# A change to a kernel

A Trainium2 kernel in raw Bass. Each change is traced through the code before it is run; then its result is given, and at the end why.

## The inputs

From the reference program:

~~~python
kernel_name = 'mk_adaln_ffn_d2_seqx_r4_a31d63'
~~~

The reference program's inputs, by name, type and shape:

~~~text
x: float32 [32, 64, 1024]
itok_B_0_15: int32 [32]
L0_cond_weights: float32 [16, 64, 64]
L0_ffn_w12: float32 [2048, 1024]
L0_ffn_b12: float32 [2048]
L0_ffn_w3: float32 [1024, 1024]
L0_ffn_b3: float32 [1024]
L1_cond_W: float32 [1024, 1024]
L1_cond_lora_A: float32 [16, 1024, 16]
L1_cond_lora_B: float32 [16, 16, 1024]
L1_ffn_W_org: float32 [1024, 1024]
L1_ffn_lora_down: float32 [8, 1024, 64]
L1_ffn_lora_up: float32 [8, 64, 1024]
L1_ffn_lora_keys: float32 [8, 128]
L1_ffn_Wq: float32 [128, 1024]
~~~

## The kernel

This version passes the check below. Parts that the changes do not touch are left out, as marked.

~~~python
from contextlib import ExitStack
import concourse.bass as bass
from concourse import mybir
from concourse.alu_op_type import AluOpType as ALU
F32 = mybir.dt.float32
F32R = mybir.dt.float32r
I32 = mybir.dt.int32
ACT = mybir.ActivationFunctionType
AX_X = mybir.AxisListType.X
P = 128
B, S, D = 32, 64, 1024
K = D // P
HALVES = 2
TOK = B * S // HALVES
TN = 512
TILES = TOK // TN
BT = TN // S
BH = TOK // S
PAIRS = BH // 2
RANK = 16
E, ER = 8, 64
KE = E * ER // P
NCOND = 16
KEY = 128
SCORE_SCALE = 1.0 / (S * KEY ** 0.5)
PRODUCTS = 7
IN_X = (0, 2, 3, 4)
TO_BLOCK = (0, 0, 2, 3, 1, 3, 2)
W11, W12, W21, W22, WE = range(5)
W_OF = (W11, W21, WE, W11, W22, W12, W21)
KINDS = ("up0", "up1", "down", "lin", "expin", "base", "expup")
STAGES = [(h, kind) for h in range(HALVES) for kind in KINDS]
NSTAGE = len(STAGES)
NPAIR = {"expup": 2}
NGROUP = {"expin": 2}
LAST = NSTAGE * PRODUCTS - 1
def np_of(s):
    return NPAIR.get(STAGES[s][1], 4)
def ng_of(s):
    return NGROUP.get(STAGES[s][1], 4)
def stage_of(h, kind):
    return h * len(KINDS) + KINDS.index(kind)
def phase_of(h, kind, i):
    return stage_of(h, kind) * PRODUCTS + i
def groups_of(s, j):
    n = ng_of(s) // 2
    return range(j * n, (j + 1) * n)
def act_first(n):
    s, i = divmod(n, PRODUCTS)
    kind = STAGES[s][1]
    if kind in ("up0", "up1"):
        if i in (0, 2, 3):
            return [("snap", n, 0)] if i != 2 else [("snap", n, 0)] + [("silu", n - 1, g) for g in groups_of(s, 1)]
    if kind in ("lin", "expin") and i in (0, 2, 3, 4):
        return [("snap", n, 0)]
    return []
def act_second(n):
    s, i = divmod(n, PRODUCTS)
    kind = STAGES[s][1]
    if kind in ("up0", "up1"):
# ... lines 61 to 66 left out
    if kind in ("lin", "expin") and i in (0, 2, 3, 4):
        return [("snap", n, 1)]
    return []
def dve_part(n, j):
    s, i = divmod(n, PRODUCTS)
    kind = STAGES[s][1]
    if kind in ("up0", "up1"):
        if i in (1, 5, 6):
            return [("add", n, j)]
        return [("gate", n, g) for g in groups_of(s, j)] if i == 4 else []
    if kind == "down":
        return [("add", n, j)] if i in (0, 2, 3) else [("addb", n, g) for g in groups_of(s, j)]
    if kind in ("lin", "expin"):
        return [("add", n, j)] if i in (1, 5, 6) else []
    return [("add", n, j)]
def dve_post(n):
    s, i = divmod(n, PRODUCTS)
    kind = STAGES[s][1]
    if kind in ("up0", "up1") and i == 6:
        return [("gate", n, g) for g in range(ng_of(s))]
    if kind == "expin":
        return {4: [("scale", n, 0)], 5: [("scale", n, 1)], 6: [("scale", n, 3), ("scale", n, 2)]}.get(i, [])
    return []
GROUP_AT, SNAP_AT, SUM_AT = {}, {}, {}
# ... lines 91 to 97 left out
def group_end(n):
    return GROUP_AT[n, ng_of(n // PRODUCTS) - 1]
def t_at(n, j):
    return 2 * n + j + 1
S_ORDER = {"S1": 1, "S2": 2, "S4": 3, "S3": 4}
def s_at(s, name):
    return 4 * s + S_ORDER[name]
T_ORDER = ("T1", "T2", "T3", "T4")
def tmade_at(s, name, j):
    k = T_ORDER.index(name)
    return 8 * s + (2 * j + k + 1 if k < 2 else 5 + 2 * (k - 2) + j)
def build(nc, x_pairs, x_t, idx, cond_t, b_upgate, b_down, lora_a, lora_b, keys_t, wq_t,
          w_up0, w_up1, w_down, w_lin, w_expin, w_base, w_expup, out_t):
    w_dram = {"up0": w_up0, "up1": w_up1, "down": w_down, "lin": w_lin, "expin": w_expin,
              "base": w_base, "expup": w_expup}
    with ExitStack() as ctx:
        def sb(name, shape, dt=F32):
            return ctx.enter_context(nc.sbuf_tensor(name, shape, dt))
        def sem(name):
            return ctx.enter_context(nc.semaphore(name))
        r = sb("r", [P, 10, 4 * TN])
        s_hi, s_lo = sb("s_hi", [P, 2, 4 * TN], F32R), sb("s_lo", [P, 2, 4 * TN], F32R)
        t_hi, t_lo = sb("t_hi", [P, 2, 16 * P], F32R), sb("t_lo", [P, 2, 16 * P], F32R)
        w = sb("w", [P, 5, 16 * P])
        st = sb("st", [P, 2, 4 * TN])
        cond_sb = sb("cond_sb", [P, NCOND, S])
        mix = sb("mix", [P, PAIRS, P])
        xr = sb("xr", [P, TILES, TN])
        wq_sb = sb("wq_sb", [P, K * KEY])
        idx_sb = sb("idx_sb", [1, B], I32)
        b_up_sb = sb("b_up_sb", [P, 2 * K])
        b_dn_sb = sb("b_dn_sb", [P, K])
        keys_sb = sb("keys_sb", [P, E])
        mask = sb("mask", [P, BT])
        ident = sb("ident", [BH, BH])
        y_sum = sb("y_sum", [P, K, BH])
        q_sb = sb("q_sb", [P, BH])
        smax, sbias = sb("smax", [BH, 1]), sb("sbias", [BH, 1])
        ssum, sinv = sb("ssum", [BH, 1]), sb("sinv", [BH, 1])
        sexp = sb("sexp", [BH, E])
        coef_rows = sb("coef_rows", [BH, E, ER])
        coef = sb("coef", [P, KE, BH])
        banks = ctx.enter_context(nc.psum_tensor("banks", [P, 8, TN], F32))
        router = banks[:, 7, :]
        lora_b_sb = r[:, 8, :].rearrange("p (t m) -> p t m", t=TILES)
        lora_a_sb = r[:, 9, :].rearrange("p (t k c) -> p t k c", t=TILES, k=K)
        a_raw = xr[:, :, :].rearrange("p t n -> p (t n)")
        idx_loaded = sem("idx_loaded")
        cond_loaded = sem("cond_loaded")
        small_loaded = sem("small_loaded")
        wq_loaded = sem("wq_loaded")
        mix_zeroed = sem("mix_zeroed")
        consts_made = sem("consts_made")
        mix_made = [sem("mix_made0"), sem("mix_made1"), sem("mix_made2")]
        x_loaded = [sem(f"x_loaded{c}") for c in range(4)]
        mixed_full = sem("mixed_full")
        mixed_copied = sem("mixed_copied")
        w_loaded = [sem(f"w_loaded{b}") for b in range(4)]
        t_made = sem("t_made")
        t_hi_done, t_ready = sem("t_hi_done"), sem("t_ready")
        s_made = sem("s_made")
        s_hi_done, s_ready = sem("s_hi_done"), sem("s_ready")
        group_done = sem("group_done")
        snapped, summed = sem("snapped"), sem("summed")
        xres_loaded = [sem(f"xres_loaded{b}") for b in range(4)]
        a_gathered, b_gathered = sem("a_gathered"), sem("b_gathered")
        a_laid = sem("a_laid")
        b_diffed = sem("b_diffed")
        xr_full, xr_ready = sem("xr_full"), sem("xr_ready")
        y_summed = sem("y_summed")
        q_full, q_copied = sem("q_full"), sem("q_copied")
        scores_full = sem("scores_full")
        max_done, bias_done, exp_done = sem("max_done"), sem("bias_done"), sem("exp_done")
        inv_done, rows_done = sem("inv_done"), sem("rows_done")
        coef_full, coef_ready = sem("coef_full"), sem("coef_ready")
        stored = [sem(f"stored{b}") for b in range(4)]
        def first_block(h, own):
            return (0 if h == 0 else 4) if own else (4 if h == 0 else 0)
        def act_blocks(s):
            h, kind = STAGES[s]
            if kind == "expup":
                return [r[:, 8 + b // 2, (b % 2) * 2 * TN:(b % 2 + 1) * 2 * TN] for b in range(4)]
            base = first_block(h, kind in ("up0", "up1", "lin"))
            return [r[:, base + b, :] for b in range(4)]
        def out_blocks(s):
            h, kind = STAGES[s]
            p, q = first_block(h, True), first_block(h, False)
            if kind in ("up0", "up1"):
                sub = int(kind[2])
                return [r[:, q + sub, :], None, r[:, q + 2 + sub, :], r[:, 8, :]]
            if kind == "lin":
                return [r[:, q + b, :] for b in range(4)]
            if kind == "expin":
                return [r[:, 8 + b // 2, (b % 2) * 2 * TN:(b % 2 + 1) * 2 * TN] for b in range(4)]
            return [r[:, p + b, :] for b in range(4)]
        def bank_of(n, g):
            return g if n % PRODUCTS in IN_X else 4 + g
        def half_banks(n, j):
            s = n // PRODUCTS
            g = groups_of(s, j)
            return banks[:, bank_of(n, g[0]):bank_of(n, g[-1]) + 1, :].rearrange("p b m -> p (b m)")
        def half_block(n, j, b=None):
            s, i = divmod(n, PRODUCTS)
            size = ng_of(s) // 2 * TN
            return out_blocks(s)[TO_BLOCK[i] if b is None else b][:, j * size:(j + 1) * size]
        def group_block(n, g, b=None):
            s, i = divmod(n, PRODUCTS)
            return out_blocks(s)[TO_BLOCK[i] if b is None else b][:, g * TN:(g + 1) * TN]
        def t_range(n, j):
            s = n // PRODUCTS
            size = ng_of(s) * np_of(s) * P // 2
            return slice(j * size, (j + 1) * size)
        def s_range(n):
            return slice(0, np_of(n // PRODUCTS) * TN)
        def s_source(n):
            s, i = divmod(n, PRODUCTS)
            a = act_blocks(s)
            return (a[0], a[1], st[:, 1, s_range(n)], st[:, 0, s_range(n)], st[:, 1, s_range(n)],
                    st[:, 0, s_range(n)], a[3])[i]
        def wait_block(eng, s, b):
            h, kind = STAGES[s]
            if kind in ("up0", "up1"):
                eng.wait_ge(mixed_copied, h * PAIRS + (PAIRS // 2 if b < 2 else PAIRS))
            elif kind == "down":
                made = phase_of(h, "up0" if b % 2 == 0 else "up1", 4 if b < 2 else 6)
                eng.wait_ge(summed, SUM_AT["gate", made, 3])
            elif kind == "lin":
                eng.wait_ge(summed, SUM_AT["addb", phase_of(h, "down", (1, 4, 6, 5)[b]), 3])
            elif kind in ("expin", "base"):
                made = phase_of(h, "lin", (1, 4, 6, 5)[b])
                if b == 1:
                    eng.wait_ge(snapped, SNAP_AT["snap", made, 1])
                else:
                    eng.wait_ge(summed, SUM_AT["add", made, 1])
            else:
                eng.wait_ge(summed, SUM_AT["scale", phase_of(h, "expin", (4, 5, 6, 6)[b]), b])
        def wait_taken(eng, n, g):
            s, i = divmod(n, PRODUCTS)
            j = 0 if g in groups_of(s, 0) else 1
            for what in (("snap", n, j),):
                if what in SNAP_AT:
                    eng.wait_ge(snapped, SNAP_AT[what])
            for what in (("add", n, j), ("addb", n, g), ("gate", n, g)):
                if what in SUM_AT and not (what[0] == "gate" and i == 6):
                    eng.wait_ge(summed, SUM_AT[what])
        def make_mixing(eng, copy, half, blocks):
            with eng.Fori(0, PAIRS // 2) as i:
                for parity, j in blocks:
                    rows = slice(j * S, (j + 1) * S)
                    v = eng.value_load(idx_sb[0:1, bass.ds(i * 4 + (half * BH + parity * 2 + j), 1)],
                                       min_val=0, max_val=NCOND - 1)
                    eng.wait_ge(cond_loaded, 32)
                    copy(mix[rows, bass.ds(i * 2 + parity, 1), rows].rearrange("p a m -> p (a m)"),
                         cond_sb[rows, bass.ds(v, 1), :].rearrange("p a m -> p (a m)")).then_inc(
                        mix_made[j * (1 + parity)], 1)
        def sync_engine(sp):
            sp.dma_start(idx_sb[:, :], idx).then_inc(idx_loaded, 16)
            def load_w(s, b):
                n = s * PRODUCTS
                if s > 0:
                    last = {W11: 3, W22: 4, W12: 5, W21: 6}[b]
                    sp.wait_ge(t_ready, t_at(n - PRODUCTS + last, 1))
                if s > 0 and b == W22:
                    sp.wait_ge(t_made, tmade_at(s - 1, "T3", 1))
                sp.dma_start(w[:, b, 0:ng_of(s) * np_of(s) * P], w_dram[STAGES[s][1]][b]).then_inc(w_loaded[b], 16)
            def load_x(h, c):
                if c >= 4:
                    sp.wait_ge(mixed_full, h * PAIRS + c - 3)
                elif h > 0:
                    sp.wait_ge(s_ready, phase_of(h - 1, "expup", 5 if c < 2 else 4) + 1)
                sp.dma_start(st[:, c % 4 // 2, c % 2 * D:(c % 2 + 1) * D], x_pairs[h * PAIRS + c]).then_inc(
                    x_loaded[c % 4], 16)
            def load_xres(h, b):
                up = stage_of(h, "up1")
                if b == 3:
                    sp.wait_ge(s_ready, up * PRODUCTS + 6 + 1)
                else:
                    sp.wait_ge(s_made, s_at(up, "S4" if b == 1 else "S3"))
                m, t = b % 2, b // 2
                src = x_t[m * 4:(m + 1) * 4, :, h * TOK + t * TN:h * TOK + (t + 1) * TN]
                sp.dma_start(r[:, first_block(h, True) + b, :].rearrange("p (k n) -> p k n", n=TN),
                             src.rearrange("k p n -> p k n")).then_inc(xres_loaded[b], 16)
            def gather_a(h, t):
                if h + t > 0:
                    sp.wait_ge(a_laid, h * TILES + t)
                if h > 0 and t == 0:
                    sp.wait_ge(group_done, group_end(phase_of(h - 1, "lin", 6)))
                with sp.Fori(0, BT) as b:
                    v = sp.value_load(idx_sb[0:1, bass.ds(b + (h * BH + t * BT), 1)], min_val=0, max_val=NCOND - 1)
                    sp.dma_start(a_raw[:, bass.ds(b * P, P)], lora_a[v]).then_inc(a_gathered, 16)
            def gather_b(h):
                sp.wait_ge(summed, SUM_AT["gate", phase_of(h, "up1", 6), 3])
                for b in range(BH):
                    v = sp.value_load(idx_sb[0:1, h * BH + b:h * BH + b + 1], min_val=0, max_val=NCOND - 1)
                    rows = slice(b % BT * RANK, (b % BT + 1) * RANK)
                    sp.dma_start(lora_b_sb[rows, b // BT, :], lora_b[v]).then_inc(b_gathered, 16)
            load_x(0, 0)
            load_x(0, 1)
# ... lines 296 to 332 left out
        def pool_engine(pool):
            pool.wait_ge(idx_loaded, 16)
            make_mixing(pool, pool.tensor_copy, 0, [(0, 0), (1, 0)])
            for dst, src in ((b_up_sb, b_upgate), (b_dn_sb, b_down), (keys_sb, keys_t)):
                pool.dma_start(dst[:, :], src).then_inc(small_loaded, 16)
            pool.memset(mask[:, :], 1.0).then_inc(consts_made, 1)
            pool.memset(ident[:, :], 0.0).then_inc(consts_made, 1)
            pool.wait_ge(consts_made, 2)
            pool.affine_select(out=mask[:, :], in_=mask[:, :], compare_op=ALU.is_ge, fill=0.0, base=0,
                               pattern=[[-RANK, BT]], channel_multiplier=1).then_inc(consts_made, 1)
            pool.wait_ge(consts_made, 3)
            pool.affine_select(out=mask[:, :], in_=mask[:, :], compare_op=ALU.is_ge, fill=0.0, base=RANK - 1,
                               pattern=[[RANK, BT]], channel_multiplier=-1).then_inc(consts_made, 1)
            pool.affine_select(out=ident[:, :], in_=ident[:, :], compare_op=ALU.not_equal, fill=1.0, base=0,
                               pattern=[[-1, BH]], channel_multiplier=1).then_inc(consts_made, 1)
            for s in range(NSTAGE):
                h, kind = STAGES[s]
# ... lines 350 to 353 left out
                if kind == "down" and h + 1 < HALVES:
                    pool.wait_ge(mixed_full, (h + 1) * PAIRS)
                    make_mixing(pool, pool.tensor_copy, h + 1, [(0, 0), (1, 0)])
                    pool.wait_ge(mix_made[0], (h + 2) * PAIRS)
                    make_mixing(pool, pool.tensor_copy, h + 1, [(0, 1), (1, 1)])
                    for parity in range(2):
                        pool.wait_ge(mix_made[1 + parity], (h + 2) * (PAIRS // 2))
        def tensor_engine(pe):
            def product(out, n, g, p, start, stop):
                slot, at = n % 2, (g * np_of(n // PRODUCTS) + p) * P
                w_hi, w_lo = t_hi[:, slot, at:at + P], t_lo[:, slot, at:at + P]
                x_hi, x_lo = s_hi[:, slot, p * TN:(p + 1) * TN], s_lo[:, slot, p * TN:(p + 1) * TN]
                pe.matmul(out, w_hi, x_hi, start=start, stop=False, skip_group_check=True)
                pe.matmul(out, w_hi, x_lo, start=False, stop=False, skip_group_check=True)
                return pe.matmul(out, w_lo, x_hi, start=False, stop=stop, skip_group_check=True)
            def wait_bank_free(n, g):
                s, i = divmod(n, PRODUCTS)
                h, kind = STAGES[s]
                if kind == "up0" and i < 2:
                    pe.wait_ge(mixed_copied, h * PAIRS + (5, 7)[i] + g // 2)
                elif kind == "expin" and i == 0 or kind == "base" and i == 0 and g < 2:
                    wait_taken(pe, n - PRODUCTS + 4, g)
                elif i == 0 and kind == "base":
                    wait_taken(pe, n - 2 * PRODUCTS + 4, g)
                elif i == 0:
                    wait_taken(pe, n - PRODUCTS + 4, g)
                elif i == 1 and kind == "lin":
                    wait_taken(pe, n - PRODUCTS + 5, g)
                    if g in (0, 3):
                        pe.wait_ge(xr_ready, h * TILES + (1 if g == 0 else 2))
                elif i == 1 and kind == "base" and g >= 2:
                    wait_taken(pe, n - 2 * PRODUCTS + 5, g)
                    pe.wait_ge(coef_ready, h + 1)
                elif i == 1:
                    wait_taken(pe, n - PRODUCTS + 5, g)
                else:
                    wait_taken(pe, n - {2: 2, 3: 1, 4: 1, 5: 4, 6: 1}[i], g)
            def lora_out(n, g, start, stop):
                i = n % PRODUCTS
                t, col = (1 if i >= 5 else 0), (g if i in (1, 6) else 4 + g) * P
                return pe.matmul(banks[:, bank_of(n, g), :], lora_b_sb[:, t, col:col + P], xr[:, t, :],
                                 start=start, stop=stop, skip_group_check=True)
            def lora_in(h, t, bank):
                s = stage_of(h, "lin")
                pe.wait_ge(a_laid, h * TILES + t + 1)
                wait_taken(pe, s * PRODUCTS - 1, bank - 4)
                for b in (2 * t, 2 * t + 1):
                    wait_block(pe, s, b)
                for k in range(K):
                    x1 = act_blocks(s)[2 * t + k // 4][:, k % 4 * TN:(k % 4 + 1) * TN]
                    last = pe.matmul(banks[:, bank, :], lora_a_sb[:, t, k, :], x1, start=(k == 0), stop=(k == K - 1))
                last.then_inc(xr_full, 1)
            def mixing(h):
                for c in range(PAIRS):
                    bank = 2 * (c % 4)
                    pe.wait_ge(mix_made[0], h * PAIRS + c + 1)
                    pe.wait_ge(mix_made[1 + c % 2], h * (PAIRS // 2) + c // 2 + 1)
                    pe.wait_ge(x_loaded[c % 4], (h * 2 + c // 4 + 1) * 16)
                    if c >= 4:
                        pe.wait_ge(mixed_copied, h * PAIRS + c - 3)
                    elif h > 0:
                        for g in (bank % 4, bank % 4 + 1):
                            wait_taken(pe, phase_of(h - 1, "expup", 4 if bank < 4 else 6), g)
                    out = banks[:, bank:bank + 2, :].rearrange("p a (k m) -> p (a k) m", m=P)
                    x_c = st[:, c % 4 // 2, c % 2 * D:(c % 2 + 1) * D]
                    for k in range(K):
                        last = pe.matmul(out[:, k, :], x_c[:, k * P:(k + 1) * P], mix[:, c, :], start=True, stop=True)
                    last.then_inc(mixed_full, 1)
            def route(h, i):
                if i == 1:
                    pe.wait_ge(wq_loaded, 16)
                    pe.wait_ge(y_summed, (h + 1) * 4)
                    wait_taken(pe, phase_of(h, "lin", 6), 3)
                    for k in range(K):
                        last = pe.matmul(router[:, 0:BH], wq_sb[:, k * P:(k + 1) * P], y_sum[:, k, :],
                                         start=(k == 0), stop=(k == K - 1))
                    last.then_inc(q_full, 1)
                if i == 2:
                    pe.wait_ge(q_copied, h + 1)
                    pe.wait_ge(small_loaded, 48)
                    pe.matmul(router[0:BH, 32:32 + E], q_sb[:, :], keys_sb[:, :],
                              start=True, stop=True).then_inc(scores_full, 1)
                if i == 4:
                    pe.wait_ge(rows_done, h + 1)
                    pe.wait_ge(consts_made, 5)
                    for k in range(KE):
                        rows = coef_rows[:, 2 * k:2 * k + 2, :].rearrange("b e r -> b (e r)")
                        last = pe.matmul(router[:, 64 + k * BH:64 + (k + 1) * BH], rows, ident[:, :],
                                         start=True, stop=True)
                    last.then_inc(coef_full, 1)
            pe.wait_ge(mix_zeroed, 2)
            for n in range(LAST + 1):
                s, i = divmod(n, PRODUCTS)
                h, kind = STAGES[s]
                if kind == "up0" and i == 0:
                    mixing(h)
                if kind == "lin" and i < 2:
                    lora_in(h, i, (4, 7)[i])
                for g in range(ng_of(s)):
                    pe.wait_ge(s_ready, n + 1)
                    pe.wait_ge(t_ready, t_at(n, 0 if g in groups_of(s, 0) else 1))
                    if s > 0 or i > 1 or kind == "up0":
                        wait_bank_free(n, g)
                    out = banks[:, bank_of(n, g), :]
                    lora = kind == "lin" and i in (1, 4, 5, 6)
                    for p in range(np_of(s)):
                        end = p == np_of(s) - 1 and not lora
                        last = product(out, n, g, p, i in (0, 1, 5) and p == 0, end)
                    if lora:
                        pe.wait_ge(xr_ready, h * TILES + (2 if i >= 5 else 1))
                        pe.wait_ge(b_gathered, (h + 1) * BH * 16)
                        if i == 6:
                            pe.wait_ge(b_diffed, h + 1)
                        last = lora_out(n, g, False, True)
                    last.then_inc(group_done, 1)
                if kind == "expin":
                    route(h, i)
        def scalar_engine(act):
            for j in range(2):
                act.dma_start(cond_sb[j * S:(j + 1) * S, :, :], cond_t).then_inc(cond_loaded, 16)
            act.wait_ge(idx_loaded, 16)
            make_mixing(act, act.copy, 0, [(1, 1)])
            def s_split(n):
                s, i = divmod(n, PRODUCTS)
                if n >= 2:
                    act.wait_ge(group_done, group_end(n - 2))
                if i in (0, 1, 6):
                    wait_block(act, s, {0: 0, 1: 1, 6: 3}[i])
                else:
                    act.wait_ge(s_made, s_at(s, {2: "S2", 3: "S1", 4: "S4", 5: "S3"}[i]))
                act.copy(s_hi[:, n % 2, s_range(n)], s_source(n)).then_inc(s_hi_done, 1)
            def t_split(n):
                s, i = divmod(n, PRODUCTS)
                for j in range(2):
                    if n >= 2:
                        act.wait_ge(group_done, group_end(n - 2))
                    if i in (0, 1, 4):
                        act.wait_ge(w_loaded[W_OF[i]], (s + 1) * 16)
                    else:
                        act.wait_ge(t_made, tmade_at(s, {2: "T2", 3: "T1", 5: "T3", 6: "T4"}[i], j))
                    cols = t_range(n, j)
                    act.copy(t_hi[:, n % 2, cols], w[:, W_OF[i], cols]).then_inc(t_hi_done, 1)
            def take(whats):
                for op, n, at in whats:
                    s, i = divmod(n, PRODUCTS)
                    h, kind = STAGES[s]
                    if op == "snap":
                        act.wait_ge(group_done, GROUP_AT[n, groups_of(s, at)[-1]])
                        if kind == "up0" and h > 0 and i in (0, 2):
                            act.wait_ge(stored[TO_BLOCK[i] // 2 * 2], 32)
                        if kind == "up1" and h > 0 and i in (0, 2):
                            act.wait_ge(stored[TO_BLOCK[i] // 2 * 2 + 1], 32)
                        if kind == "up1" and i == 3:
                            act.wait_ge(summed, SUM_AT["gate", n - PRODUCTS + 3, 3])
                        act.copy(half_block(n, at), half_banks(n, at)).then_inc(snapped, 1)
                    else:
                        sub, j = int(kind[2]), (0 if at in groups_of(s, 0) else 1)
                        act.wait_ge(small_loaded, 48)
                        act.wait_ge(summed, SUM_AT["add", n, j])
                        m = sub * 4 + at
                        act.activation(group_block(n, at), group_block(n, at), ACT.Silu,
                                       bias=b_up_sb[:, m:m + 1]).then_inc(snapped, 1)
            def mixing(h):
                for c in range(PAIRS):
                    t = c // (PAIRS // 2)
                    act.wait_ge(mixed_full, h * PAIRS + c + 1)
                    base = first_block(h, True) + 2 * t
                    dst = r[:, base:base + 2, :].rearrange("p a (k n) -> p (a k) n", n=TN)
                    src = banks[:, 2 * (c % 4):2 * (c % 4) + 2, :].rearrange("p a (k m) -> p (a k) m", m=P)
                    act.copy(dst[:, :, c % 4 * P:(c % 4 + 1) * P], src).then_inc(mixed_copied, 1)
                    if c == PAIRS // 2 - 1:
                        s_split(phase_of(h, "up0", 0))
            def lay_a(h, t):
                act.wait_ge(a_gathered, (h * TILES + t + 1) * BT * 16)
                if h > 0 and t == 0:
                    act.wait_ge(group_done, group_end(phase_of(h - 1, "expup", 6)))
                act.copy(lora_a_sb[:, t, :, :].rearrange("p k (b c) -> p k b c", c=RANK),
                         a_raw.rearrange("p (b k c) -> p k b c", k=K, c=RANK)).then_inc(a_laid, 1)
            def store(h, b, j):
                act.wait_ge(summed, SUM_AT["add", phase_of(h, "expup", (1, 4, 6, 5)[b]), j])
                m, t = b % 2, b // 2
                k = m * 4 + 2 * j
                dst = out_t[k:k + 2, :, h * TOK + t * TN:h * TOK + (t + 1) * TN].rearrange("k p n -> p k n")
                src = r[:, first_block(h, True) + b, j * 2 * TN:(j + 1) * 2 * TN].rearrange("p (k n) -> p k n", n=TN)
                act.dma_start(dst, src).then_inc(stored[b], 16)
            t_split(0)
            mixing(0)
            for n in range(LAST + 1):
                s, i = divmod(n, PRODUCTS)
                h, kind = STAGES[s]
                if n > 0:
                    take(act_second(n - 1))
# ... lines 546 to 560 left out
                        store(h, b, 0)
                        store(h, b, 1)
                    if i == 6:
                        store(h, 2, 0)
                        store(h, 2, 1)
                        if h + 1 < HALVES:
                            mixing(h + 1)
            for b in range(4):
                act.wait_ge(stored[b], HALVES * 2 * 16)
        def vector_engine(dve):
            def lo(out, value, hi):
                return dve.tensor_tensor(out, value, hi.bitcast(F32), ALU.subtract)
            dve.memset(mix[0:S, :, S:P], 0.0).then_inc(mix_zeroed, 1)
            dve.memset(mix[S:P, :, 0:S], 0.0).then_inc(mix_zeroed, 1)
            dve.wait_ge(idx_loaded, 16)
            make_mixing(dve, dve.tensor_copy, 0, [(0, 1)])
            def s_split(n):
                dve.wait_ge(s_hi_done, n + 1)
                lo(s_lo[:, n % 2, s_range(n)], s_source(n), s_hi[:, n % 2, s_range(n)]).then_inc(s_ready, 1)
            def t_split(n):
                for j in range(2):
                    cols = t_range(n, j)
                    dve.wait_ge(t_hi_done, t_at(n, j))
                    lo(t_lo[:, n % 2, cols], w[:, W_OF[n % PRODUCTS], cols],
                       t_hi[:, n % 2, cols]).then_inc(t_ready, 1)
            def t_sums(s, i):
                n = s * PRODUCTS
                for j in range(2):
                    cols = t_range(n, j)
                    if i == 0:
                        dve.wait_ge(w_loaded[W12], (s + 1) * 16)
                        dve.wait_ge(t_ready, t_at(n, j))
                        dve.tensor_tensor(w[:, W11, cols], w[:, W12, cols], w[:, W11, cols],
                                          ALU.subtract).then_inc(t_made, 1)
                        dve.wait_ge(w_loaded[W22], (s + 1) * 16)
# ... lines 596 to 609 left out
            def s_sum(s, name):
                a, n = act_blocks(s), s * PRODUCTS
                lower, upper = st[:, 0, s_range(n)], st[:, 1, s_range(n)]
                if name == "S1":
# ... lines 614 to 617 left out
                    if STAGES[s][1] == "up0":
                        dve.wait_ge(mixed_full, (STAGES[s][0] + 1) * PAIRS)
                    dve.tensor_tensor(lower, a[2], a[3], ALU.add).then_inc(s_made, 1)
                elif name == "S2":
                    wait_block(dve, s, 0)
# ... lines 623 to 631 left out
            def take(whats):
                for op, n, at in whats:
                    s, i = divmod(n, PRODUCTS)
                    h, kind = STAGES[s]
                    if op == "add":
                        dve.wait_ge(group_done, GROUP_AT[n, groups_of(s, at)[-1]])
                        if kind in ("up0", "up1", "lin", "expin"):
                            dve.wait_ge(snapped, SNAP_AT["snap", n - {1: 1, 5: 2, 6: 4}[i], at])
                        elif kind == "down":
                            dve.wait_ge(xres_loaded[TO_BLOCK[i]], (h + 1) * 16)
                        elif i in (1, 5, 6):
                            dve.wait_ge(summed, SUM_AT["add", n - {1: 1, 5: 2, 6: 4}[i], at])
                        dve.tensor_tensor(half_block(n, at), half_banks(n, at), half_block(n, at),
                                          ALU.add).then_inc(summed, 1)
                    elif op == "addb":
                        j = 0 if at in groups_of(s, 0) else 1
                        dve.wait_ge(group_done, GROUP_AT[n, at])
                        if i == 4:
                            dve.wait_ge(xres_loaded[1], (h + 1) * 16)
                            dve.wait_ge(small_loaded, 48)
                        else:
                            dve.wait_ge(summed, SUM_AT["add", n - {1: 1, 5: 2, 6: 4}[i], j])
                            dve.wait_ge(small_loaded, 48)
                        m = TO_BLOCK[i] % 2 * 4 + at
                        dve.scalar_tensor_tensor(out=group_block(n, at), in0=banks[:, bank_of(n, at), :],
                                                 scalar=b_dn_sb[:, m:m + 1], in1=group_block(n, at),
                                                 op0=ALU.add, op1=ALU.add).then_inc(summed, 1)
                    elif op == "gate":
                        sub = int(kind[2])
                        m = K + sub * 4 + at
                        if i == 4:
                            dve.wait_ge(group_done, GROUP_AT[n, at])
                            dve.wait_ge(snapped, SNAP_AT["silu", n - 3, at])
                            up, gate = banks[:, bank_of(n, at), :], group_block(n, at, 0)
                        else:
                            j = 0 if at in groups_of(s, 0) else 1
                            dve.wait_ge(snapped, SNAP_AT["silu", n, at])
                            dve.wait_ge(summed, SUM_AT["add", n - 1, j])
                            up, gate = group_block(n, at, 3), group_block(n, at, 2)
                        dve.wait_ge(small_loaded, 48)
                        dve.scalar_tensor_tensor(out=gate, in0=up, scalar=b_up_sb[:, m:m + 1], in1=gate,
                                                 op0=ALU.add, op1=ALU.mult).then_inc(summed, 1)
                    else:
                        dve.wait_ge(coef_ready, h + 1)
                        made = n // PRODUCTS * PRODUCTS + (1, 4, 6, 5)[at]
                        if at == 1:
                            dve.wait_ge(snapped, SNAP_AT["snap", made, 1])
                        else:
                            dve.wait_ge(summed, SUM_AT["add", made, 1])
                        t, m = at // 2, at % 2
                        block = out_blocks(s)[at].rearrange("p (k b n) -> p k b n", k=2, n=S)
                        by = coef[:, 2 * m:2 * m + 2, t * BT:(t + 1) * BT].unsqueeze(3).to_broadcast([P, 2, BT, S])
                        dve.tensor_tensor(block, block, by, ALU.mult).then_inc(summed, 1)
            def mask_xr(h, t, bank):
                dve.wait_ge(consts_made, 5)
                dve.wait_ge(xr_full, h * TILES + t + 1)
                dve.tensor_tensor(xr[:, t, :].rearrange("p (b n) -> p b n", n=S),
                                  banks[:, bank, :].rearrange("p (b n) -> p b n", n=S),
                                  mask[:, :].unsqueeze(2).to_broadcast([P, BT, S]), ALU.mult).then_inc(xr_ready, 1)
            def sum_y(s, b):
                wait_block(dve, s, b)
                t, m = b // 2, b % 2
                dve.tensor_reduce(y_sum[:, m * 4:(m + 1) * 4, t * BT:(t + 1) * BT],
                                  act_blocks(s)[b].rearrange("p (k b n) -> p k b n", k=4, n=S),
                                  AX_X, ALU.add).then_inc(y_summed, 1)
            def route(h, i):
                if i == 2:
                    dve.wait_ge(q_full, h + 1)
                    dve.tensor_copy(q_sb[:, :], router[:, 0:BH]).then_inc(q_copied, 1)
                if i == 3:
                    dve.wait_ge(scores_full, h + 1)
                    dve.reduce_max(smax[:, :], router[0:BH, 32:32 + E], AX_X).then_inc(max_done, 1)
                    dve.wait_ge(max_done, h + 1)
                    dve.tensor_scalar(sbias[:, :], smax[:, :], -SCORE_SCALE, None, ALU.mult).then_inc(bias_done, 1)
                if i == 4:
                    dve.wait_ge(exp_done, h + 1)
                    dve.reciprocal(sinv[:, :], ssum[:, :]).then_inc(inv_done, 1)
                    dve.wait_ge(inv_done, h + 1)
                    dve.tensor_scalar(coef_rows[:, :, :], sexp[:, :].unsqueeze(2).to_broadcast([BH, E, ER]),
                                      sinv[:, :], None, ALU.mult).then_inc(rows_done, 1)
                if i == 5:
                    dve.wait_ge(coef_full, h + 1)
                    dve.tensor_copy(coef[:, :, :].rearrange("p k b -> p (k b)"),
                                    router[:, 64:64 + KE * BH]).then_inc(coef_ready, 1)
            t_split(0)
            s_split(0)
            for n in range(LAST + 1):
                s, i = divmod(n, PRODUCTS)
                h, kind = STAGES[s]
                if n > 0 and not (kind == "up0" and i == 0):
                    take(dve_part(n - 1, 1))
                if kind == "expin":
                    route(h, i)
                if i in (2, 3):
                    s_sum(s, "S4" if i == 2 else "S3")
                if kind == "lin" and i == 0:
                    mask_xr(h, 0, 4)
                if n < LAST:
                    if (n + 1) % (len(KINDS) * PRODUCTS):
                        s_split(n + 1)
                    t_split(n + 1)
                if kind == "lin" and i == 1:
                    mask_xr(h, 1, 7)
                if n > 0:
                    take(dve_post(n - 1))
                if (kind == "lin" and i in (2, 5, 6)) or (kind == "expin" and i == 0):
                    sum_y(stage_of(h, "expin"), {2: 0, 5: 1, 6: 3, 0: 2}[i])
                if i < 3:
# ... lines 740 to 750 left out
            def _(sp):
                sync_engine(sp)
            @block.gpsimd
            def _(pool):
                pool_engine(pool)
            @block.tensor
            def _(pe):
                tensor_engine(pe)
            @block.scalar
            def _(act):
                scalar_engine(act)
            @block.vector
            def _(dve):
                vector_engine(dve)
def kernel(x, itok_B_0_15, L0_cond_weights, L0_ffn_w12, L0_ffn_b12, L0_ffn_w3, L0_ffn_b3,
# ... lines 766 to 770 left out
    def blocks(wt, pairs, groups):
        wt = np.asarray(wt).reshape(2, pairs, P, 2, groups, P)
        return wt.transpose(0, 3, 2, 4, 1, 5).reshape(4, P, groups * pairs * P)
# ... lines 774 to 798 left out
    args = {name: nc.dram_tensor(name + "_in", a.shape, mybir.dt.from_np(a.dtype), kind="ExternalInput").ap()
            for name, a in ins.items()}
    out_t = nc.dram_tensor("out_t", (K, P, B * S), F32, kind="ExternalOutput").ap()
# ... lines 802 to 806 left out
~~~

## The check

Each version is built for the chip and then run in the instruction-level simulator with its race detector on. The run must end, and the outputs must be finite and agree with the reference within bounds. A version can fail by a data race, a semaphore race, a deadlock, NaN or inf, wrong values, a read of memory that it has not written, or a refusal by the build. The simulator fills memory that was never written with NaN and refuses most reads of bytes that still belong to an earlier tile.

## Change 1, to the kernel above

~~~diff
--- before.py
+++ after.py
@@ -121,14 +121,16 @@
         w = sb("w", [P, 5, 16 * P])
         st = sb("st", [P, 2, 4 * TN])
         cond_sb = sb("cond_sb", [P, NCOND, S])
-        mix = sb("mix", [P, PAIRS, P])
-        xr = sb("xr", [P, TILES, TN])
+        mix = sb("mix", [P, PAIRS, S])
+        xr = sb("xr", [P, TILES, P])
+        a_rows = sb("a_rows", [P, BT, P])
         wq_sb = sb("wq_sb", [P, K * KEY])
         idx_sb = sb("idx_sb", [1, B], I32)
         b_up_sb = sb("b_up_sb", [P, 2 * K])
         b_dn_sb = sb("b_dn_sb", [P, K])
         keys_sb = sb("keys_sb", [P, E])
         mask = sb("mask", [P, BT])
+        pair_mask = sb("pair_mask", [P, 2])
         ident = sb("ident", [BH, BH])
         y_sum = sb("y_sum", [P, K, BH])
         q_sb = sb("q_sb", [P, BH])
@@ -141,13 +143,12 @@
         router = banks[:, 7, :]
         lora_b_sb = r[:, 8, :].rearrange("p (t m) -> p t m", t=TILES)
         lora_a_sb = r[:, 9, :].rearrange("p (t k c) -> p t k c", t=TILES, k=K)
-        a_raw = xr[:, :, :].rearrange("p t n -> p (t n)")
+        a_raw = a_rows[:, :, :].rearrange("p b n -> p (b n)")
         idx_loaded = sem("idx_loaded")
         cond_loaded = sem("cond_loaded")
         small_loaded = sem("small_loaded")
         wq_loaded = sem("wq_loaded")
-        mix_zeroed = sem("mix_zeroed")
-        consts_made = sem("consts_made")
+        consts_made, masks_made = sem("consts_made"), sem("masks_made")
         mix_made = [sem("mix_made0"), sem("mix_made1"), sem("mix_made2")]
         x_loaded = [sem(f"x_loaded{c}") for c in range(4)]
         mixed_full = sem("mixed_full")
@@ -247,7 +248,7 @@
                     v = eng.value_load(idx_sb[0:1, bass.ds(i * 4 + (half * BH + parity * 2 + j), 1)],
                                        min_val=0, max_val=NCOND - 1)
                     eng.wait_ge(cond_loaded, 32)
-                    copy(mix[rows, bass.ds(i * 2 + parity, 1), rows].rearrange("p a m -> p (a m)"),
+                    copy(mix[rows, bass.ds(i * 2 + parity, 1), :].rearrange("p a m -> p (a m)"),
                          cond_sb[rows, bass.ds(v, 1), :].rearrange("p a m -> p (a m)")).then_inc(
                         mix_made[j * (1 + parity)], 1)
         def sync_engine(sp):
@@ -388,11 +389,17 @@
                     wait_taken(pe, n - PRODUCTS + 5, g)
                 else:
                     wait_taken(pe, n - {2: 2, 3: 1, 4: 1, 5: 4, 6: 1}[i], g)
-            def lora_out(n, g, start, stop):
+            def lora_out(n):
                 i = n % PRODUCTS
-                t, col = (1 if i >= 5 else 0), (g if i in (1, 6) else 4 + g) * P
-                return pe.matmul(banks[:, bank_of(n, g), :], lora_b_sb[:, t, col:col + P], xr[:, t, :],
-                                 start=start, stop=stop, skip_group_check=True)
+                t = 1 if i >= 5 else 0
+                for turn in range(4):
+                    for q in range(4):
+                        g, rows = (turn + q) % 4, slice(32 * q, 32 * (q + 1))
+                        col = (g if i in (1, 6) else 4 + g) * P
+                        fresh = i in (1, 5) and g >= 2 and turn == 0
+                        last = pe.matmul(banks[:, bank_of(n, g), q * P:(q + 1) * P], lora_b_sb[rows, t, col:col + P],
+                                         xr[rows, t, :], start=fresh, stop=False, skip_group_check=True)
+                return last
             def lora_in(h, t, bank):
                 s = stage_of(h, "lin")
                 pe.wait_ge(a_laid, h * TILES + t + 1)
@@ -401,7 +408,10 @@
                     wait_block(pe, s, b)
                 for k in range(K):
                     x1 = act_blocks(s)[2 * t + k // 4][:, k % 4 * TN:(k % 4 + 1) * TN]
-                    last = pe.matmul(banks[:, bank, :], lora_a_sb[:, t, k, :], x1, start=(k == 0), stop=(k == K - 1))
+                    for q in range(4):
+                        cols = slice(32 * q, 32 * (q + 1))
+                        last = pe.matmul(banks[cols, bank, 0:P], lora_a_sb[:, t, k, cols], x1[:, q * P:(q + 1) * P],
+                                         start=(k == 0), stop=(k == K - 1), skip_group_check=True)
                 last.then_inc(xr_full, 1)
             def mixing(h):
                 for c in range(PAIRS):
@@ -414,10 +424,12 @@
                     elif h > 0:
                         for g in (bank % 4, bank % 4 + 1):
                             wait_taken(pe, phase_of(h - 1, "expup", 4 if bank < 4 else 6), g)
-                    out = banks[:, bank:bank + 2, :].rearrange("p a (k m) -> p (a k) m", m=P)
                     x_c = st[:, c % 4 // 2, c % 2 * D:(c % 2 + 1) * D]
                     for k in range(K):
-                        last = pe.matmul(out[:, k, :], x_c[:, k * P:(k + 1) * P], mix[:, c, :], start=True, stop=True)
+                        for j in range(2):
+                            rows = slice(j * S, (j + 1) * S)
+                            last = pe.matmul(banks[:, bank + j, k * S:(k + 1) * S], x_c[rows, k * P:(k + 1) * P],
+                                             mix[rows, c, :], start=True, stop=True, skip_group_check=True)
                     last.then_inc(mixed_full, 1)
             def route(h, i):
                 if i == 1:
@@ -441,7 +453,6 @@
                         last = pe.matmul(router[:, 64 + k * BH:64 + (k + 1) * BH], rows, ident[:, :],
                                          start=True, stop=True)
                     last.then_inc(coef_full, 1)
-            pe.wait_ge(mix_zeroed, 2)
             for n in range(LAST + 1):
                 s, i = divmod(n, PRODUCTS)
                 h, kind = STAGES[s]
@@ -449,23 +460,26 @@
                     mixing(h)
                 if kind == "lin" and i < 2:
                     lora_in(h, i, (4, 7)[i])
+                lora = kind == "lin" and i in (1, 4, 5, 6)
                 for g in range(ng_of(s)):
                     pe.wait_ge(s_ready, n + 1)
                     pe.wait_ge(t_ready, t_at(n, 0 if g in groups_of(s, 0) else 1))
-                    if s > 0 or i > 1 or kind == "up0":
+                    if (s > 0 or i > 1 or kind == "up0") and not (lora and g >= 2):
                         wait_bank_free(n, g)
                     out = banks[:, bank_of(n, g), :]
-                    lora = kind == "lin" and i in (1, 4, 5, 6)
+                    fresh = i in (0, 1, 5) and not (lora and g >= 2)
                     for p in range(np_of(s)):
-                        end = p == np_of(s) - 1 and not lora
-                        last = product(out, n, g, p, i in (0, 1, 5) and p == 0, end)
-                    if lora:
+                        last = product(out, n, g, p, fresh and p == 0, p == np_of(s) - 1)
+                    if lora and g == 1:
                         pe.wait_ge(xr_ready, h * TILES + (2 if i >= 5 else 1))
                         pe.wait_ge(b_gathered, (h + 1) * BH * 16)
                         if i == 6:
                             pe.wait_ge(b_diffed, h + 1)
-                        last = lora_out(n, g, False, True)
-                    last.then_inc(group_done, 1)
+                        for later in (2, 3):
+                            wait_bank_free(n, later)
+                        lora_out(n).then_inc(group_done, 2)
+                    elif not (lora and g == 0):
+                        last.then_inc(group_done, 1)
                 if kind == "expin":
                     route(h, i)
         def scalar_engine(act):
@@ -519,8 +533,9 @@
                     act.wait_ge(mixed_full, h * PAIRS + c + 1)
                     base = first_block(h, True) + 2 * t
                     dst = r[:, base:base + 2, :].rearrange("p a (k n) -> p (a k) n", n=TN)
-                    src = banks[:, 2 * (c % 4):2 * (c % 4) + 2, :].rearrange("p a (k m) -> p (a k) m", m=P)
-                    act.copy(dst[:, :, c % 4 * P:(c % 4 + 1) * P], src).then_inc(mixed_copied, 1)
+                    dst = dst[:, :, c % 4 * P:(c % 4 + 1) * P].rearrange("p k (j m) -> p j k m", m=S)
+                    src = banks[:, 2 * (c % 4):2 * (c % 4) + 2, :].rearrange("p j (k m) -> p j k m", m=S)
+                    act.copy(dst, src).then_inc(mixed_copied, 1)
                     if c == PAIRS // 2 - 1:
                         s_split(phase_of(h, "up0", 0))
             def lay_a(h, t):
@@ -570,8 +585,6 @@
         def vector_engine(dve):
             def lo(out, value, hi):
                 return dve.tensor_tensor(out, value, hi.bitcast(F32), ALU.subtract)
-            dve.memset(mix[0:S, :, S:P], 0.0).then_inc(mix_zeroed, 1)
-            dve.memset(mix[S:P, :, 0:S], 0.0).then_inc(mix_zeroed, 1)
             dve.wait_ge(idx_loaded, 16)
             make_mixing(dve, dve.tensor_copy, 0, [(0, 1)])
             def s_split(n):
@@ -683,11 +696,11 @@
                         by = coef[:, 2 * m:2 * m + 2, t * BT:(t + 1) * BT].unsqueeze(3).to_broadcast([P, 2, BT, S])
                         dve.tensor_tensor(block, block, by, ALU.mult).then_inc(summed, 1)
             def mask_xr(h, t, bank):
-                dve.wait_ge(consts_made, 5)
+                dve.wait_ge(masks_made, 1)
                 dve.wait_ge(xr_full, h * TILES + t + 1)
                 dve.tensor_tensor(xr[:, t, :].rearrange("p (b n) -> p b n", n=S),
-                                  banks[:, bank, :].rearrange("p (b n) -> p b n", n=S),
-                                  mask[:, :].unsqueeze(2).to_broadcast([P, BT, S]), ALU.mult).then_inc(xr_ready, 1)
+                                  banks[:, bank, 0:P].rearrange("p (b n) -> p b n", n=S),
+                                  pair_mask[:, :].unsqueeze(2).to_broadcast([P, 2, S]), ALU.mult).then_inc(xr_ready, 1)
             def sum_y(s, b):
                 wait_block(dve, s, b)
                 t, m = b // 2, b % 2
@@ -715,6 +728,9 @@
                                     router[:, 64:64 + KE * BH]).then_inc(coef_ready, 1)
             t_split(0)
             s_split(0)
+            dve.wait_ge(consts_made, 5)
+            dve.tensor_reduce(pair_mask[:, :], mask[:, :].rearrange("p (q b) -> p b q", b=2), AX_X,
+                              ALU.add).then_inc(masks_made, 1)
             for n in range(LAST + 1):
                 s, i = divmod(n, PRODUCTS)
                 h, kind = STAGES[s]
~~~

### Trace

1. The hunks, in order.
- Allocations: `mix` goes to `[P, PAIRS, S]`, `xr` to `[P, TILES, P]`; `a_rows` and `pair_mask` are new.
- `a_raw` becomes a view of `a_rows`; `mix_zeroed` goes, `masks_made` comes.
- `make_mixing`: the destination columns are now all 64.
- `lora_out`: 16 matmuls with K=32, over four banks.
- `lora_in`: four 32-column tiles per k into columns 0:128 of bank 4 or 7.
- PE `mixing`: two K=64 matmuls per k, into `bank` and `bank + 1`.
- PE loop: the `mix_zeroed` wait goes; lora runs once, after g=1, with `group_done` raised by 2.
- ACT `mixing`: the copy is reordered.
- DVE: two memsets go; `mask_xr` uses `pair_mask`, which a new reduce makes before the loop.

2. Space and views. With PAIRS 8 and TILES 2, bytes per partition change by -2048 (`mix`), -3072 (`xr`), +4096 (`a_rows`) and +8. The total falls. `a_raw` is 8*128 = 1024 wide, as `lay_a` needs for its `(b k c)` view of 8*8*16. With `xr` no longer aliased, `gather_a` writes only `a_rows`, and `a_laid` still protects its reuse.

3. Does any read of `mix` now meet unwritten bytes? Pool writes rows 0:64 of every pair. DVE and ACT write rows 64:128 of the even and odd pairs, all 64 columns. PE waits `mix_made[0]` for c+1 and `mix_made[1 + c % 2]` for c//2+1, so both halves of pair c exist. The removed zeros have no reader left, and the removed wait guarded only them.

4. PE `mixing`. For c=0: k=0, j=0 writes bank 0 columns 0:64 from rows 0:64; j=1 writes bank 1 columns 0:64 from rows 64:128. At k=7 the columns are 448:512. Each row tile keeps its own bank. Every `start=True` clears bits only; earlier columns keep their data, as the Trainium skill states for `first_mm`. For c=4 the banks are 0 and 1 again, after `mixed_copied` 1. The last matmul raises `mixed_full`, and matmuls complete in program order by that skill's TensorE page.

ACT reads `(j, k, m)`, stepping 512, 64, 1, and writes steps 64, 512, 1. Batch j lands at column j*64 of each k block, where the block-diagonal product put it. Three free dims fit the four-dim layout.

5. `lora_in`. Tile q takes `lora_a_sb` columns 32q:32q+32, the ranks of batches 2q and 2q+1, and tokens q*128:(q+1)*128, the same two batches. The output starts at partition 0, 32, 64 or 96, a legal column tile. Could one tile's `start` erase another's partial sum? The zero region is bank × quadrant, and each tile owns one quadrant. Column tiles may share a bank in disjoint partitions. All 128×128 values read by `mask_xr` are written.

6. `pair_mask`. `mask[p, b]` is 1 where p//16 equals b. Viewing b as `(q b)` and summing over q gives 1 at b = (p//16)%2. Partition 37 has p//16 = 2, so column 0: batch 4-of-16-row counting aside, that is the first of pair 1, which is right. DVE waits `consts_made` 5 (two memsets, three selects), and `mask_xr` waits `masks_made` 1. Pool reaches its five increments without DVE's later work, so the new wait ends.

7. `lora_out` coverage. `lora_b_sb` row b%8*16 matches row group q for batches 2q and 2q+1; `xr[rows, t, :]` holds those tokens; output columns are q*128. Turns 0 to 3 visit (q,g): (0,0)(1,1)(2,2)(3,3); (0,1)(1,2)(2,3)(3,0); (0,2)(1,3)(2,0)(3,1); (0,3)(1,0)(2,1)(3,2). Every (q,g) occurs once.

For i=1 and 5, g=2 starts at q=2 and g=3 at q=3. The start clears the whole bank's bits, the other three quarters then overwrite, and the g=2,3 products run with `fresh` False and add. For g=0,1 the product starts the bank and lora adds. For i=4 and 6 nothing starts, and both add to the earlier product as intended. The changed `stop` flags carry no data effect by the skill; `skip_group_check` is set on these matmuls.

8. Do different row tiles hit one bank together? Within a turn the four banks differ. Across turns, tile 1 writes g=1 in turn 0 and tile 0 writes it in turn 1, three instructions later, with no semaphore between. The skill warns that simultaneous row-tile writes in one bank × quadrant collide, and that software must separate them. Tile 0 can start its second matmul only once its first has streamed; tile 1 started a few nanoseconds after that first one, so its tail may overlap. The bytes are disjoint columns, and matmuls start and end in program order. On silicon this is a narrow exposure that the code does not close; whether the detector reports it does not follow from the code. It stays as a residual risk for B.

9. Are the banks free? Before `lora_out`, g=0,1 have passed `wait_bank_free` and the loop `for later in (2, 3)` waits for the rest. For lin i=1, g=0 needs `xr_ready` 2h+1, and g=3 needs 2h+2, so `mask_xr` has finished reading banks 4 and 7. For i=4 the snap of i=3 is waited; for i=5 the add of i=1; for i=6 the add of i=5.

10. Can the earlier waits deadlock? At lin i=1, `group_done` for g=0,1 now follows `xr_ready` 2h+2. DVE makes it through `mask_xr(h, 1, 7)` after `s_split(n+1)` and `t_split(n+1)`. Those need ACT's splits, which wait `group_end(n-1)`, not group n. `dve_part` for lin i=0 is empty, and `add(n, 0)` is absent from the printed lines before `mask_xr`. `act_first` is empty at lin i=1. For i=6, the add of i=5 comes at the top of DVE's iteration. Parts of the ACT and DVE loops are left out; the printed order shows no cycle.

11. Counts. Lora phases raise `group_done` by 0, 2, 1, 1, still 4. A wait for group 0 or 1 passes after the final lora matmul, when both banks are complete. Within the phase PE then writes only g=2,3 banks while DVE (ACT at i=4) reads g=0,1. The skill's overview says compute semaphores step by 1, so a step of 2 leaves a small doubt about the build; nothing printed refuses it.

12. Old `xr` readers: half 1's `mask_xr` waits an `xr_full` from a later PE matmul, after half 0's reads. No overwrite is early.

13. Weighing. No certain fault was found. The riskiest new access is the rotating row-tile write of `lora_out`; `g, rows = (turn + q) % 4, ...` keeps concurrent tiles in different banks, save the turn boundary, and `for later in (2, 3)` guards the readers. The step of 2 ranks below it. The forecast is a pass, with B the main alternative.

Verdict before the run: it passes the check (chance of passing: 69 in 100).

### Result

The version failed with a data race.

~~~text
PsumBankConflict: PSUM bank conflict (core 0): PE WRITE(banks) and the earlier PE WRITE(banks) both use PSUM bank 5, partitions 0-31, and nothing orders them: the earlier instruction is PE instruction #1274 and engine PE is only synchronized with PE instructions through #1248. PSUM collision: two Tensor Engine matmuls from different row tiles (stationary operands at SBUF partitions 32 and 0, tiling mode 32x128) write the same PSUM bank quadrant (partitions 0-127 and 0-127) without ordering. The PE array runs different row tiles of one tiling mode concurrently; on trn2 this is NRT error 1004 (PSUM_COLLISION) at 4 or more fp32 columns per matmul and silently wrong sums at 1-2 columns.
Prior Instruction I-2633 :  PE Matmult out=[dt.float32@banks_set+2688:[[4096, 128], [1, 128]]] in=[dt.float32@xr_set+8192:[[256, 32], [1, 128]], dt.float32@r_set+671872:[[20480, 32], [1, 128]]] start_tensor_calc=False stop_tensor_calc=False tile_size=(32, 128) tile_position=(32, 0) 
Current Instruction I-2636 :  PE Matmult out=[dt.float32@banks_set+2560:[[4096, 128], [1, 128]]] in=[dt.float32@xr_set:[[256, 32], [1, 128]], dt.float32@r_set+16512:[[20480, 32], [1, 128]]] start_tensor_calc=False stop_tensor_calc=False tile_size=(32, 128) tile_position=(0, 0) 
~~~

## Trying a fix

Step 8 found it: #1274, `xr_set+8192` at row tile 32, is q=1, g=1 in turn 0; I-2636 at row tile 0 is q=0, g=1 in turn 1. Both write bank 5. Each turn of `lora_out` needs a wait on the completed previous turn.

~~~diff
--- before.py
+++ after.py
@@ -150,4 +150,5 @@
         wq_loaded = sem("wq_loaded")
         consts_made, masks_made = sem("consts_made"), sem("masks_made")
+        lora_turned = sem("lora_turned")
         mix_made = [sem("mix_made0"), sem("mix_made1"), sem("mix_made2")]
         x_loaded = [sem(f"x_loaded{c}") for c in range(4)]
@@ -393,5 +394,8 @@
                 i = n % PRODUCTS
                 t = 1 if i >= 5 else 0
+                before = 3 * (n // (len(KINDS) * PRODUCTS) * 4 + (1, 4, 5, 6).index(i))
                 for turn in range(4):
+                    if turn > 0:
+                        pe.wait_ge(lora_turned, before + turn)
                     for q in range(4):
                         g, rows = (turn + q) % 4, slice(32 * q, 32 * (q + 1))
@@ -400,4 +404,6 @@
                         last = pe.matmul(banks[:, bank_of(n, g), q * P:(q + 1) * P], lora_b_sb[rows, t, col:col + P],
                                          xr[rows, t, :], start=fresh, stop=False, skip_group_check=True)
+                    if turn < 3:
+                        last.then_inc(lora_turned, 1)
                 return last
             def lora_in(h, t, bank):
~~~

The fourth matmul of turns 0 to 2 raises `lora_turned` on completion, and matmuls complete in order, so each wait covers the whole previous turn. Counts run from 1 to 24 over eight calls, each waited for before the next increment. Between calls, bank reuse already waits for DVE or ACT. One semaphore is added. The remaining risk is a later fault, in half 1 or in the values, that the stop at turn 1 hid; a pass is more likely. Chance of passing: 84 in 100.

The patched version passed the check.

The pass confirms that a completion wait before turns 1 to 3 cures the fault, with `lora_in`, the K=64 mixing and the `group_done` step of 2 kept. The patched version was not run on a chip. It gives up the overlap of tiles 2 and 3 with tile 0 of the next turn. Mixing needs no such wait, since each row tile keeps its own bank. The pass does not prove any hunk taken alone.

## Why change 1 failed

The rule that decides the case is on the Trainium skill's PSUM page: two row tiles may not write one bank and quadrant at the same time, and software has to order them. Disjoint columns do not help. Before the change each lora matmul used all 128 rows, so there was only one row tile and queue order was enough. A chip is exposed too: the skill reports error 1004 from four fp32 columns, and these matmuls write 128. This kernel was not run on a chip.

The trace in hindsight. Step 8 found the pair and the rule, then let them go. It called the case "a narrow exposure" and set beside it that "the bytes are disjoint columns, and matmuls start and end in program order". Collisions go by bank and quadrant, and in-order starts and completions still allow overlap: the skill shows row tiles starting about 4 ns apart. That tile 0's first matmul has streamed says nothing of whether tile 1's has completed.

Step 8 also said that the detector's answer "does not follow from the code". That is fair in part, since the check's list names a data race but no PSUM bank conflict. But no PE wait lies between the turns, and the rule that the step cited asks software to separate such writes, so a failure was the better forecast. Step 13's "No certain fault was found" followed from this.

Step 11's doubt about raising `group_done` by 2 was unfounded for this check: the patched version keeps `.then_inc(group_done, 2)` and passes.

To carry over. When a change splits matmuls into row tiles that rotate over PSUM banks, check each turn boundary as well as each turn: a bank and quadrant passed from one row tile to another of the same tiling mode needs a completion wait, direct or through another engine, or an explicit drain between the two writes, whatever columns they use.
